# A change to a kernel

A Trainium2 kernel in raw Bass. Each change is traced through the code before it is run; then its result is given, and at the end why.

## The inputs

From the reference program:

~~~python
kernel_name = 'mk_macaron_d1_jaxref_r4_8e966c'
_drawn_inputs = setup_inputs
def setup_inputs(seed: int=0):
    np.random.seed(seed)
    _w = jnp.asarray
    def _L0_attn_setup():
        import jax, jax.numpy as jnp
        import numpy as np
        B, S, D, H = (4, 512, 256, 16)
        DK = D // H
        key = jax.random.key(seed)
        ks = jax.random.split(key, 5)
        scale = 1.0 / np.sqrt(D)
        x = jax.random.normal(ks[0], (B, S, D), dtype=jnp.float32)
        w_q = jax.random.normal(ks[1], (D, D), dtype=jnp.float32) * scale
        w_k = jax.random.normal(ks[2], (D, D), dtype=jnp.float32) * scale
        w_v = jax.random.normal(ks[3], (D, D), dtype=jnp.float32) * scale
        w_o = jax.random.normal(ks[4], (D, D), dtype=jnp.float32) * scale
        b_o = jnp.zeros((D,), dtype=jnp.float32)
        return {'x': x, 'w_q': w_q, 'w_k': w_k, 'w_v': w_v, 'w_o': w_o, 'b_o': b_o}
    _L0_attn_in = _L0_attn_setup()
    def _L0_ffn_setup():
        import jax, jax.numpy as jnp
        import numpy as np
        import math
        D_IN = 256
        FEATURES = (1024, 1024, 256)
        BATCH, SEQ = (8, 512)
        def _conn_dense(kernel_bool, x):
            w = jnp.where(kernel_bool, jnp.float32(1.0), jnp.float32(-1.0))
            return x @ w
        key = jax.random.key(seed)
        kx, kk0, kk1, kk2 = jax.random.split(key, 4)
        x = jax.random.normal(kx, (BATCH, SEQ, D_IN), dtype=jnp.float32)
        k0 = jax.random.randint(kk0, (2 * D_IN, FEATURES[0]), 0, 2).astype(jnp.bool_)
        k1 = jax.random.randint(kk1, (FEATURES[0], FEATURES[1]), 0, 2).astype(jnp.bool_)
        k2 = jax.random.randint(kk2, (FEATURES[1], FEATURES[2]), 0, 2).astype(jnp.bool_)
        s0 = jnp.asarray(1.0 / math.sqrt(2 * D_IN), dtype=jnp.float32)
        s1 = jnp.asarray(1.0 / math.sqrt(FEATURES[0]), dtype=jnp.float32)
        s2 = jnp.asarray(1.0 / math.sqrt(FEATURES[1]), dtype=jnp.float32)
        return {'x': x, 'k0': k0, 'k1': k1, 'k2': k2, 's0': s0, 's1': s1, 's2': s2}
    _L0_ffn_in = _L0_ffn_setup()
    _d = {'L0_attn_x': _L0_attn_in['x'], 'L0_attn_w_q': _L0_attn_in['w_q'], 'L0_attn_w_k': _L0_attn_in['w_k'], 'L0_attn_w_v': _L0_attn_in['w_v'], 'L0_attn_w_o': _L0_attn_in['w_o'], 'L0_attn_b_o': _L0_attn_in['b_o'], 'L0_ffn_k0': _L0_ffn_in['k0'], 'L0_ffn_k1': _L0_ffn_in['k1'], 'L0_ffn_k2': _L0_ffn_in['k2'], 'L0_ffn_s0': _L0_ffn_in['s0'], 'L0_ffn_s1': _L0_ffn_in['s1'], 'L0_ffn_s2': _L0_ffn_in['s2']}
    _x0 = _d['L0_attn_x']
    _d['L0_attn_x'] = jax.random.normal(jax.random.fold_in(jax.random.key(seed), 1), (2, 2048, 256), dtype=_x0.dtype)
    del _x0
    return _d
def setup_inputs(seed=0):
    import zlib
    import numpy as np
    out = dict(_drawn_inputs(seed))
    spreads = {'L0_attn_b_o': (0.0, 0.1)}
    factors = {}
    for name, (base, spread) in spreads.items():
        noise = np.random.default_rng([zlib.crc32(name.encode()), seed]).standard_normal(out[name].shape)
        drawn = base * np.exp(spread * noise) if base else spread * noise
        out[name] = jnp.asarray(drawn.astype(out[name].dtype))
    for name, factor in factors.items():
        out[name] = (out[name] * factor).astype(out[name].dtype)
    return out
~~~

## The kernel

This version passes the check below. Parts that the changes do not touch are left out, as marked.

~~~python
from contextlib import ExitStack
import concourse.bass as bass
from concourse import mybir
F32 = mybir.dt.float32
F16 = mybir.dt.float16
U8 = mybir.dt.uint8
U32 = mybir.dt.uint32
ALU = mybir.AluOpType
ACT = mybir.ActivationFunctionType
AX = mybir.AxisListType
RMAX = bass.bass_isa.ReduceOp.max
P = 128
BATCH, SEQ, D = 2, 2048, 256
HEADS, DK = 16, 16
HID = 1024
TOK = BATCH * SEQ
CH = 512
NCH = TOK // CH
TPC = CH // P
DT = D // P
HT = HID // P
EPS = 1e-5
X_SCALE = 2.0 ** 8
# ... lines 24 to 28 left out
MASK_A, MASK_B = 2.0 ** 15, -60000.0
# ... lines 30 to 32 left out
QCH = SEQ // CH
# ... lines 34 to 38 left out
ST_BANKS, P_SLOTS = 3, 4
# ... lines 40 to 44 left out
class LayerNormSems:
    def __init__(self, new):
        self.gate = new("gate")
        self.stat = new("stat")
        self.mv = new("mv")
        self.ve = new("ve")
        self.sd = new("sd")
        self.step = new("step")
        self.rstd = new("rstd")
        self.xn = new("xn")
class FfnSems:
    def __init__(self, new):
        self.t_ps = new("t_ps")
        self.xh = new("xh")
        self.xl = new("xl")
        self.l0_ps = new("l0_ps")
        self.l0_hi = new("l0_hi")
        self.l0_lo = new("l0_lo")
        self.l1_ps = new("l1_ps")
        self.l1_hi = new("l1_hi")
        self.l1_lo = new("l1_lo")
        self.l2_ps = new("l2_ps")
        self.res = new("res")
class PhaseASems:
    def __init__(self, new):
        self.x_in = new("x_in")
        self.k0_in = new("k0_in")
        self.k1_in = new("k1_in")
        self.k2_in = new("k2_in")
        self.w_in = new("w_in")
        self.s_in = new("s_in")
# ... lines 76 to 81 stand in the diff
        self.w0d = new("w0d")
        self.w0 = new("w0")
        self.w1 = new("w1")
        self.w2 = new("w2")
        self.wmax = new("wmax")
        self.wamax = new("wamax")
        self.wchain = new("wchain")
        self.wscale = new("wscale")
        self.wt_ps = new("wt_ps")
        self.wt = new("wt")
        self.t2_ps = new("t2_ps")
        self.x2_t = new("x2_t")
        self.qk_ps = new("qk_ps")
        self.qk_hi = new("qk_hi")
        self.qk_lo = new("qk_lo")
        self.v_ps = new("v_ps")
        self.v_ev = new("v_ev")
        self.qk_st = new("qk_st")
        self.v_st = new("v_st")
        self.gate = new("gate")
class PhaseBSems:
    def __init__(self, new):
        self.rows_zero = new("rows_zero")
        self.rows_const = new("rows_const")
        self.qk_in0 = new("qk_in0")
        self.qk_in1 = new("qk_in1")
        self.v_in0 = new("v_in0")
        self.v_in1 = new("v_in1")
        self.s_ready = new("s_ready")
        self.s_done = new("s_done")
        self.m_neg = new("m_neg")
# ... lines 113 to 115 left out
        self.st_ready = new("st_ready")
# ... lines 117 to 147 left out
class FfnBuffers:
    def __init__(self, sbuf, psum, sems):
        self.xh = sbuf("xh", [P, DT, CH], F16)
        self.xl = sbuf("xl", [P, DT, CH], F16)
        self.h1h = sbuf("h1h", [P, HT, CH], F16)
        self.h1l = sbuf("h1l", [P, HT, CH], F16)
        self.h2h = sbuf("h2h", [P, HT, CH], F16)
        self.h2l = sbuf("h2l", [P, HT, CH], F16)
        self.mm = psum("mm", [P, 4, CH])
        self.acc = psum("acc", [P, 2, 2 * D])
        self.tr = psum("tr", [P, DT, CH])
        self.sem = sems
def wait(eng, sem, value):
    if not isinstance(value, int) or value > 0:
        eng.wait_ge(sem, value)
def build(nc, x, w_q, w_k, w_v, w_o, b_o, k0, k1, k2, s0, s1, s2, out):
    x_chunks = x.rearrange("b (c t p) d -> (b c) p t d", t=TPC, p=P)
    out_chunks = out.rearrange("b (c t p) d -> (b c) p t d", t=TPC, p=P)
    qk_scr = nc.dram_tensor("qk_scr", (2, 2, BATCH * PAIRS * 2 * DK, SEQ), F16).ap()
    v_scr = nc.dram_tensor("v_scr", (BATCH * PAIRS, SEQ, 64), F32).ap()
    ctx_scr = nc.dram_tensor("ctx_scr", (BATCH * PAIRS, P, SEQ), F32).ap()
    with ExitStack() as top:
        def sbuf(stack, name, shape, dt):
            return stack.enter_context(nc.sbuf_tensor(name, shape, dt))
        def psum(stack, name, shape):
            return stack.enter_context(nc.psum_tensor(name, shape, F32))
        def sem(stack, prefix):
            return lambda name: stack.enter_context(nc.semaphore(prefix + name))
        x_res = sbuf(top, "x_res", [P, NCH * TPC, D], F32)
        w0 = sbuf(top, "w0", [P, DT, HID], F16)
        w1 = sbuf(top, "w1", [P, HT, HID], F16)
        w2 = sbuf(top, "w2", [P, HT, D], F16)
        w_t = sbuf(top, "w_t", [P, 4, DT, D], F32)
# ... lines 181 to 188 stand in the diff
        proj_in = sbuf(top, "proj_in", [P, DT, CH], F32)
        qk_buf = [sbuf(top, f"qk{u}", [P, 4, SEQ], F16) for u in range(2)]
        v_buf = [sbuf(top, f"v{u}", [P, QT, 64], F32) for u in range(2)]
        m_part = [sbuf(top, f"m_part{u}", [P, QT, 2, QCH], F32) for u in range(2)]
        m_neg = sbuf(top, "m_neg", [P, 2, TPC], F32)
        m_col = sbuf(top, "m_col", [P, 2, 2, TPC], F16)
        m_row = sbuf(top, "m_row", [4 * TPC, P], F16)
        HEAD_ROWS = (slice(0, 64), slice(64, 128))
        SHIFT_ROWS = (slice(64, 66), slice(0, 2))
        ALL_ROWS = (slice(0, 66), slice(0, 128))
        def load_pair(sp, u, pair):
            for h in range(2):
                for g in range(4):
                    rows = slice(h * 64 + g * DK, h * 64 + (g + 1) * DK)
                    src = bass.ds(pair * 2 * DK + h * DK, DK)
                    sp.dma_start(q_part(u, h, rows, slice(0, SEQ)), qk_scr[g // 2, 0, src, :]).then_inc(qk_in[u], 16)
                    sp.dma_start(k_part(u, h, rows, slice(0, SEQ)), qk_scr[g % 2, 1, src, :]).then_inc(qk_in[u], 16)
            sp.dma_start(v_buf[u][:, :, :], v_scr[bass.ds(pair, 1)].rearrange("o (t p) e -> p (o t) e", p=P)).then_inc(v_in[u], 16)
        def k_part(u, h, rows, cols):
            return qk_buf[u][rows, h, cols]
        def q_part(u, h, rows, cols):
            return qk_buf[u][rows, 2 + h, cols]
        ffn_memory = {}
        def ffn_sbuf(n, shape, dt):
            if n not in ffn_memory:
                ffn_memory[n] = sbuf(top, "ffn_" + n, shape, dt)
            return ffn_memory[n]
        def ffn_psum(n, shape):
            if n not in ffn_memory:
                ffn_memory[n] = psum(top, "ffn_" + n, shape)
            return ffn_memory[n]
        def x_tile(c, t):
# ... lines 221 to 223 left out
        def ln_buffers(name):
            return LayerNormBuffers(lambda n, shape, dt: sbuf(top, f"{name}_{n}", shape, dt), LayerNormSems(sem(top, name + "_")))
        def dve_ln_stats(ln, c):
# ... lines 227 to 233 left out
            nc.vector.tensor_scalar(ln.ve[:, :], ln.mv[:, :, 1], EPS, None, ALU.add).then_inc(ln.sem.ve, 1)
# ... lines 235 to 237 left out
        def dve_ln_finish(ln, c, xn_read):
# ... lines 239 to 241 left out
            nc.vector.tensor_tensor(ln.nt[:, :], ln.rs[:, :], ln.rs[:, :], ALU.mult).then_inc(ln.sem.step, 1)
            wait(nc.vector, ln.sem.step, c * 4 + 2)
            nc.vector.tensor_tensor(ln.sd[:, :], ln.nt[:, :], ln.ve[:, :], ALU.mult).then_inc(ln.sem.step, 1)
            wait(nc.vector, ln.sem.step, c * 4 + 3)
            nc.vector.tensor_scalar(ln.nt[:, :], ln.sd[:, :], -0.5, 1.5, ALU.mult, ALU.add).then_inc(ln.sem.step, 1)
            wait(nc.vector, ln.sem.step, c * 4 + 4)
            nc.vector.tensor_tensor(ln.rstd[:, :], ln.rs[:, :], ln.nt[:, :], ALU.mult).then_inc(ln.sem.rstd, 1)
            wait(nc.vector, ln.sem.rstd, c + 1)
            wait(nc.vector, xn_read, c)
            for t in range(TPC):
                ins = nc.vector.tensor_scalar(ln.xn[:, t, :], x_tile(c, t), ln.mv[:, t, 0:1], ln.rstd[:, t:t + 1],
                                              ALU.subtract, ALU.mult)
            ins.then_inc(ln.sem.xn, 1)
        def pe_transpose(ln, ps, done):
            for kt in range(DT):
                for t in range(TPC):
                    ins = nc.tensor.transpose(ps[:, kt, t * P:(t + 1) * P], ln.xn[:, t, kt * P:(kt + 1) * P], ident[:, :])
            ins.then_inc(done, 1)
        def ffn_buffers(name):
            return FfnBuffers(ffn_sbuf, ffn_psum, FfnSems(sem(top, name + "_")))
        def pe_l0(f, c, free):
            wait(nc.tensor, f.sem.xl, c + 1)
            for m in range(HT):
                free(m)
                for kt in range(DT):
                    for part in (f.xh, f.xl):
                        ins = nc.tensor.matmul(f.mm[:, m % 4, :], w0[:, kt, m * P:(m + 1) * P], part[:, kt, :],
                                               start=(kt == 0 and part is f.xh), stop=(kt == DT - 1 and part is f.xl))
                ins.then_inc(f.sem.l0_ps, 1)
        def pe_l1(f, c, ms, free, fill=None):
            for m in ms:
                free(m)
                for kt in range(HT):
                    if m == 0:
                        wait(nc.tensor, f.sem.l0_lo, c * HT + kt + 1)
                    for part in (f.h1h, f.h1l):
                        ins = nc.tensor.matmul(f.mm[:, m % 4, :], w1[:, kt, m * P:(m + 1) * P], part[:, kt, :],
                                               start=(kt == 0 and part is f.h1h), stop=(kt == HT - 1 and part is f.h1l))
                    if kt == HT - 1:
                        ins.then_inc(f.sem.l1_ps, 1)
                    if fill and kt % (HT // 2) == HT // 2 - 1:
                        fill()
        def pe_l2(f, c, free, fill=None):
            for t in range(TPC):
                if t % 2 == 0:
                    free(t // 2)
                for kt in range(HT):
                    if t == 0:
                        wait(nc.tensor, f.sem.l1_lo, c * HT + kt + 1)
                    for part in (f.h2h, f.h2l):
                        ins = nc.tensor.matmul(f.acc[:, t // 2, t % 2 * D:(t % 2 + 1) * D], part[:, kt, t * P:(t + 1) * P],
                                               w2[:, kt, :], start=(kt == 0 and part is f.h2h),
                                               stop=(kt == HT - 1 and part is f.h2l))
                if t % 2 == 1:
                    ins.then_inc(f.sem.l2_ps, 1)
# ... lines 297 to 302 left out
        def dve_x(f, c):
            wait(nc.vector, f.sem.xh, c + 1)
            for kt in range(DT):
                ins = nc.vector.scalar_tensor_tensor(out=f.xl[:, kt, :], in0=f.tr[:, kt, :], scalar=X_SCALE,
                                                     in1=f.xh[:, kt, :], op0=ALU.mult, op1=ALU.subtract)
            ins.then_inc(f.sem.xl, 1)
        def act_hidden(f, c, ms, layer):
            ps, hi, dst = ((f.sem.l0_ps, f.sem.l0_hi, f.h1h), (f.sem.l1_ps, f.sem.l1_hi, f.h2h))[layer]
            for m in ms:
# ... lines 312 to 317 left out
                nc.scalar.activation(dst[:, m, :], f.mm[:, m % 4, :], ACT.Relu).then_inc(hi, 1)
        def dve_hidden(f, c, ms, layer):
            hi, lo, src, dst = ((f.sem.l0_hi, f.sem.l0_lo, f.h1h, f.h1l), (f.sem.l1_hi, f.sem.l1_lo, f.h2h, f.h2l))[layer]
            for m in ms:
                wait(nc.vector, hi, c * HT + m + 1)
                nc.vector.scalar_tensor_tensor(out=dst[:, m, :], in0=f.mm[:, m % 4, :], scalar=0.0, in1=src[:, m, :],
                                               op0=ALU.max, op1=ALU.subtract).then_inc(lo, 1)
        def dve_residual(f, c, js=range(2)):
            for j in js:
                wait(nc.vector, f.sem.l2_ps, c * 2 + j + 1)
                nc.vector.scalar_tensor_tensor(out=x_tiles(c, 2 * j, 2), in0=f.acc[:, j, :], scalar=ffn_scale[:, 0:1],
                                               in1=x_tiles(c, 2 * j, 2), op0=ALU.mult, op1=ALU.add).then_inc(f.sem.res, 1)
        ln1, ln2, ln3 = ln_buffers("ln1"), ln_buffers("ln2"), ln_buffers("ln3")
        fa, fc = ffn_buffers("a"), ffn_buffers("c")
        sa, sb, sc = PhaseASems(sem(top, "a_")), PhaseBSems(sem(top, "b_")), PhaseCSems(sem(top, "c_"))
        qk_in, v_in = (sb.qk_in0, sb.qk_in1), (sb.v_in0, sb.v_in1)
        block = top.enter_context(nc.Block())
        ctx_in = qk_buf[0][:, 0:2, :].bitcast(F32).rearrange("p a (t n) -> p a t n", t=DT)
        wgt_in = qk_buf[0][:, 2:4, :].bitcast(F32).rearrange("p a (t n) -> p a t n", t=DT)
        def load_ctx(sp, b, i):
            for a in range(2):
                for hf in range(DT):
                    src = ctx_scr.rearrange("(b q) (h a e) n -> b a (q h) e n", b=BATCH, h=2, a=2)[
                        bass.ds(b, 1), a, hf * 8:(hf + 1) * 8, :, bass.ds(i * CH, CH)].rearrange("o g e n -> (o g) e n")
                    for dst, e in ((ctx_in, 0), (wgt_in, DK)):
                        sp.dma_start(dst[:, a, hf, :], src[:, e:e + DK, :]).then_inc(sc.ctx_in, 16)
        def pe_out_proj(pe, c, free):
            wait(pe, sc.ctx_n, c + 1)
            for t in range(TPC):
                if t % 2 == 0:
                    free(t // 2)
                for kt in range(DT):
                    ins = nc.tensor.matmul(fc.acc[:, t // 2, t % 2 * D:(t % 2 + 1) * D], proj_in[:, kt, t * P:(t + 1) * P],
                                           w_t[:, 3, kt, :], start=(kt == 0), stop=(kt == DT - 1))
                if t % 2 == 1:
                    ins.then_inc(sc.o_ps, 1)
        units = [("unit", t, r) for i in range(QCH) for t in range(TPC * i, TPC * i + TPC) for r in range(i + 1)]
        last_unit = {i: max(n for n, x in enumerate(units) if x[1] // TPC == i) for i in range(QCH)}
        def with_turns(lo, hi):
            seq = []
            for n in range(lo, hi):
# ... lines 359 to 367 left out
        def step_slots(s):
            i = chunk_of[s]
            out = []
            for par in range(2):
                kb = 2 * (s - first_step[i]) + par
                c0 = max(0, (kb - TPC * i) * P)
                if kb == 1 and i == 0:
                    c0 = 0
                for h in range(2):
                    out.append((kb, h, c0))
            return out
        def schedule(u, last):
            plan = [[] for _ in range(4 * STEPS)]
            work = [(u, x) for x in OWN] + [(1 - u, x) for x in AHEAD]
            for use, ((buf, x), point) in enumerate(zip(work, OWN_POINTS + AHEAD_POINTS)):
                if buf == u or not last:
                    plan[point].append((buf, x, use))
            return plan
        def diagonal(s):
            return chunk_of[s] * TPC <= step_slots(s)[0][0]
        body_steps = [(u, s) for u in range(BODY_PAIRS) for s in range(STEPS)]
        LOAD_STEP = AHEAD_POINTS[0] // 4
        OUT_PROJ_STEP = STEPS - 6
        EXPS, NSTEP = 4 * len(body_steps), len(body_steps)
        def bank(k):
            return 1 if k == EXPS - 1 else k % ST_BANKS
        def bank_free(k):
            return next(n for n in range(k - 1, k - EXPS, -1) if bank(n % EXPS) == bank(k)) + 1
        EARLY = [0] * 15 + [1] * 3 + [0]
        EARLY_T2 = 4
        slots = EARLY + [n % 2 for n in range(len(EARLY), len(AHEAD))]
        s_ps = (fa.tr, fa.acc)
        def pe_item(u, x, slot, done, cols):
            wait(nc.tensor, sb.s_done, done)
            if x[0] == "unit":
                _, t, r = x
                i = t // TPC
                w = CH if r < i else (t % TPC + 1) * P
                nc.tensor.sem_inc(sb.gate_pe, 1)
                for h in range(2):
# ... lines 408 to 416 stand in the diff
                                       start=True, stop=True)
            ins.then_inc(sb.s_ready, 1)
        def dve_item(u, x, use, slot, chunks):
            wait(nc.vector, sb.s_ready, use + 1)
            if x[0] == "unit":
                _, t, r = x
                i = t // TPC
                w = CH if r < i else (t % TPC + 1) * P
                nc.vector.tensor_reduce(m_part[u][:, t, :, r], s_ps[slot][:, :, 0:w], AX.X, ALU.max).then_inc(sb.s_done, 1)
                if units.index(x) == last_unit[i]:
                    wait(nc.vector, sb.s_done, use + 1)
                    nc.vector.tensor_reduce(m_neg.rearrange("p h t -> p t h"), m_part[u][:, i * TPC:(i + 1) * TPC, :, 0:i + 1], AX.X,
                                            ALU.max, negate=True).then_inc(sb.m_neg, 1)
                    wait(nc.vector, sb.m_neg, chunks + 1)
                    nc.vector.tensor_scalar(m_col[:, :, 0, :], m_neg[:, :, :], 1.0 / M_SCALE, None,
                                            ALU.mult).then_inc(sb.m_hi, 1)
                    wait(nc.vector, sb.m_hi, chunks + 1)
                    nc.vector.scalar_tensor_tensor(out=m_col[:, :, 1, :], in0=m_neg[:, :, :], scalar=1.0 / M_SCALE,
                                                   in1=m_col[:, :, 0, :], op0=ALU.mult, op1=ALU.subtract).then_inc(sb.m_cols, 1)
            else:
                wait(nc.vector, sb.rows_in, chunks * 32)
                nc.vector.tensor_copy(m_row[:, :], s_ps[slot][0:4 * TPC, 0, 0:P]).then_inc(sb.s_done, 1)
        def sp_rows(sp, u, i, use):
            wait(sp, sb.s_done, use + 1)
            for h in range(2):
                sp.dma_start(q_part(u, h, SHIFT_ROWS[h], slice(i * CH, (i + 1) * CH)),
                             m_row[2 * TPC * h:2 * TPC * (h + 1), :]).then_inc(sb.rows_in, 16)
        def pe_early(n):
            before = max([m + 1 for m in range(n) if slots[m] == slots[n]], default=0)
            pe_item(0, AHEAD[n], slots[n], before, AHEAD[n][1] + 1)
        def dve_early(n):
            dve_item(0, AHEAD[n], n, slots[n], AHEAD[n][1] if AHEAD[n][0] == "turn" else AHEAD[n][1] // TPC)
        with ExitStack() as st:
            k0_u8 = sbuf(st, "k0_u8", [P, 2 * DT, HID], U8)
            k1_u8 = sbuf(st, "k1_u8", [P, HT, HID], U8)
            k2_u8 = sbuf(st, "k2_u8", [P, HT, D], U8)
# ... lines 453 to 458 stand in the diff
            w0_mul = sbuf(st, "w0_mul", [P, 1], F32)
            w1_mul = sbuf(st, "w1_mul", [P, 1], F32)
            w1_add = sbuf(st, "w1_add", [P, 1], F32)
            w_max = sbuf(st, "w_max", [P, 2], F32)
            w_amax = sbuf(st, "w_amax", [P, 2], F32)
            w_lim = sbuf(st, "w_lim", [P, 2], F32)
            w_pow = sbuf(st, "w_pow", [P, 2], F32)
            w_inv = sbuf(st, "w_inv", [P, 2], F32)
            qk_hi = sbuf(st, "qk_hi", [P, 2 * DT, CH], F16)
            qk_lo = sbuf(st, "qk_lo", [P, 2 * DT, CH], F16)
            v_pad = sbuf(st, "v_pad", [P, TPC, HEADS, 32], F32)
            f = fa
            se = sa
            def pe_t1(c, first=False):
                wait(nc.tensor, ln1.sem.xn, c + 1)
                if first:
                    wait(nc.tensor, f.sem.xl, c)
                else:
                    wait(nc.tensor, se.x2_t, c - 1)
                pe_transpose(ln1, f.tr, f.sem.t_ps)
            def pe_t2(c, last=False):
                wait(nc.tensor, ln2.sem.xn, c + 1)
                if last:
                    wait(nc.tensor, sb.s_done, EARLY.index(1))
                else:
                    wait(nc.tensor, f.sem.xl, c + 2)
                pe_transpose(ln2, f.tr, se.t2_ps)
            def pe_qk(c, src, bank_free, fill=None):
                wait(nc.tensor, se.x2_t, c + 1)
                for j in range(2 * DT):
                    bank_free(j)
                    for kt in range(DT):
                        ins = nc.tensor.matmul(f.mm[:, j, :], w_t[:, j // DT, kt, j % DT * P:(j % DT + 1) * P],
                                               src[:, kt, :], start=(kt == 0), stop=(kt == DT - 1))
                    ins.then_inc(se.qk_ps, 1)
                    if fill:
                        fill()
            def pe_v(c, src, bank_free):
                for t in range(TPC):
                    if t % 2 == 0:
                        bank_free(t // 2)
                    for kt in range(DT):
                        ins = nc.tensor.matmul(f.acc[:, t // 2, t % 2 * D:(t % 2 + 1) * D], src[:, kt, t * P:(t + 1) * P],
                                               w_t[:, 2, kt, :], start=(kt == 0), stop=(kt == DT - 1))
                    if t % 2 == 1:
                        ins.then_inc(se.v_ps, 1)
            def act_x2(c, dst):
                wait(nc.scalar, se.t2_ps, c + 1)
                if dst is proj_in:
                    wait(nc.scalar, se.v_ps, c * 2)
                nc.scalar.activation(dst[:, :, :], f.tr[:, :, :], ACT.Copy).then_inc(se.x2_t, 1)
# ... lines 510 to 525 left out
            def dve_qk(c, js):
                for j in js:
                    wait(nc.vector, se.qk_hi, c * 4 + j + 1)
                    nc.vector.scalar_tensor_tensor(out=qk_lo[:, j, :], in0=f.mm[:, j, :],
                                                   scalar=qk_scale[:, j // DT:j // DT + 1], in1=qk_hi[:, j, :],
                                                   op0=ALU.mult, op1=ALU.subtract).then_inc(se.qk_lo, 1)
            @block.sync
            def _(sp):
                sp.dma_start(x_res[:, 0:TPC, :], x_chunks[0]).then_inc(se.x_in, 16)
                sp.dma_start(k0_u8[:, :, :], k0.rearrange("(t p) f -> p t f", p=P)).then_inc(se.k0_in, 16)
                for n, s in enumerate((s0, s1, s2)):
                    sp.dma_start(s_in[:, n:n + 1], s.rearrange("(a b) -> a b", a=1).to_broadcast([P, 1])).then_inc(se.s_in, 16)
                sp.dma_start(k1_u8[:, :, :], k1.rearrange("(t p) f -> p t f", p=P)).then_inc(se.k1_in, 16)
                for n, w in enumerate((w_q, w_k, w_v, w_o)):
# ... lines 540 to 545 left out
                                 x_chunks[bass.ds(c, 1)].rearrange("o p t d -> (o p) t d")).then_inc(se.x_in, 16)
                def store(b, i):
                    for n, part in enumerate((qk_hi, qk_lo)):
                        if n == 0:
                            wait(sp, se.qk_lo, b * (QCH * 4) + i * 4 + 4)
                        for j in range(2 * DT):
                            sp.dma_start(qk_scr[n, j // DT, b * D + j % DT * P:b * D + (j % DT + 1) * P, bass.ds(i * CH, CH)],
                                         part[:, j, :]).then_inc(se.qk_st, 16)
                    wait(sp, se.v_ev, b * (QCH * 2) + i * 2 + 2)
                    for t in range(TPC):
                        sp.dma_start(v_scr[b * PAIRS:(b + 1) * PAIRS, bass.ds(i * CH + t * P, P), :].rearrange("g p e -> p g e"),
                                     v_pad[:, t, :, :].rearrange("p (g h) e -> p g (h e)", h=2)).then_inc(se.v_st, 16)
                with sp.Fori(0, QCH) as i:
                    store(0, i)
                sp.wait_ge(se.qk_st, QCH * 128)
                sp.wait_ge(se.v_st, QCH * 64)
                sp.wait_ge(sb.rows_const, 4)
                load_pair(sp, 0, 0)
                with sp.Fori(0, QCH - 2) as i:
                    store(1, i)
                sp_rows(sp, 0, 0, AHEAD.index(("turn", 0)))
                store(1, QCH - 2)
                store(1, QCH - 1)
            @block.gpsimd
            def _(pool):
                nc.gpsimd.memset(ident[:, :], 0.0).then_inc(se.zero, 1)
                nc.gpsimd.memset(mask[:, :], 0.0).then_inc(se.zero, 1)
                nc.gpsimd.memset(v_pad[:, :, :, DK:32], 1.0).then_inc(se.vones, 1)
                pool.wait_ge(se.zero, 2)
                nc.gpsimd.affine_select(out=ident[:, :], in_=ident[:, :], compare_op=ALU.not_equal, fill=1.0, base=0,
                                        pattern=[[-1, P]], channel_multiplier=1).then_inc(se.consts, 1)
                nc.gpsimd.affine_select(out=mask[:, :], in_=mask[:, :], compare_op=ALU.is_ge, fill=MASK_B, base=0,
# ... lines 578 to 584 stand in the diff
                    rows = slice(hf * HT // 2, (hf + 1) * HT // 2)
                    nc.gpsimd.tensor_scalar(w1[:, rows, :], k1_u8[:, rows, :], w1_mul[:, 0:1], w1_add[:, 0:1],
                                            ALU.mult, ALU.add).then_inc(se.w1, 1)
                pool.wait_ge(se.wmax, 2)
                nc.gpsimd.partition_all_reduce(w_amax[:, :], w_max[:, :], P, RMAX).then_inc(se.wamax, 1)
                pool.wait_ge(se.wamax, 1)
                for u in range(2):
                    nc.gpsimd.memset(k_part(u, 0, SHIFT_ROWS[0], slice(0, SEQ)), M_SCALE).then_inc(sb.rows_const, 1)
                    nc.gpsimd.memset(k_part(u, 1, slice(0, 64), slice(0, SEQ)), 0.0).then_inc(sb.rows_zero, 1)
                    nc.gpsimd.memset(q_part(u, 1, slice(0, 64), slice(0, SEQ)), 0.0).then_inc(sb.rows_zero, 1)
# ... lines 595 to 600 stand in the diff
                    pool.sem_inc(sb.gate_pool, 1)
                    for t in range(TPC):
                        nc.gpsimd.tensor_tensor(x_tile(c, t), x_tile(c, t), bo_row[:, :], ALU.add).then_inc(sb.bo_add, 1)
            @block.vector
            def _(dve):
                dve.wait_ge(se.x_in, 16)
                dve_ln_stats(ln1, 0)
                dve.wait_ge(se.s_in, 48)
                nc.vector.tensor_scalar(sgn[:, :], s_in[:, :], 0.0, 2.0, ALU.is_ge, ALU.mult).then_inc(se.sgn, 1)
                dve.wait_ge(se.sgn, 1)
                nc.vector.tensor_scalar(s_abs[:, :], sgn[:, :], -1.0, None, ALU.add).then_inc(se.sgn, 1)
                dve.wait_ge(se.sgn, 2)
                nc.vector.tensor_scalar(w0_mul[:, :], s_abs[:, 0:1], 2.0 * W0_SCALE, None, ALU.mult).then_inc(se.sprep, 1)
                nc.vector.tensor_scalar(w1_mul[:, :], s_abs[:, 1:2], 2.0 * W1_SCALE, None, ALU.mult).then_inc(se.sprep, 1)
                nc.vector.tensor_scalar(w1_add[:, :], s_abs[:, 1:2], -W1_SCALE, None, ALU.mult).then_inc(se.sprep, 1)
                nc.vector.tensor_tensor(s_prod[:, :], s_abs[:, 0:2], s_in[:, 0:2], ALU.mult).then_inc(se.sgn, 1)
                dve_ln_finish(ln1, 0, f.sem.t_ps)
                dve.wait_ge(se.k0_in, 16)
                nc.vector.tensor_tensor(w_diff[:, :, :], k0_u8[:, 0:DT, :], k0_u8[:, DT:, :], ALU.subtract).then_inc(se.w0d, 1)
                dve.wait_ge(se.w0d, 1)
                dve.wait_ge(se.sprep, 1)
                nc.vector.tensor_scalar(w0[:, :, :], w_diff[:, :, :], w0_mul[:, 0:1], None, ALU.mult).then_inc(se.w0, 1)
                dve_x(f, 0)
                dve_hidden(f, 0, range(HT), 0)
                dve.wait_ge(se.sgn, 3)
                nc.vector.tensor_tensor(s_prod[:, 0:1], s_prod[:, 0:1], s_prod[:, 1:2], ALU.mult).then_inc(se.sgn, 1)
                dve.wait_ge(se.sgn, 4)
                nc.vector.tensor_scalar(ffn_scale[:, :], s_prod[:, 0:1], s_in[:, 2:3], 2.0 * FFN_UNSCALE,
                                        ALU.mult, ALU.mult).then_inc(se.sgn, 1)
                dve.wait_ge(se.k2_in, 16)
                nc.vector.tensor_scalar(w2[:, :, :], k2_u8[:, :, :], 2.0, -1.0, ALU.mult, ALU.add).then_inc(se.w2, 1)
# ... lines 632 to 645 left out
                nc.vector.tensor_scalar(exp_scale[:, :], w_pow[:, 0:1], w_pow[:, 1:2],
                                        DK ** -0.5 / QK_SCALE ** 2, ALU.mult, ALU.mult).then_inc(se.wscale, 1)
                dve.wait_ge(se.wchain, 3)
                nc.vector.tensor_scalar(qk_scale[:, :], w_inv[:, :], QK_SCALE, None, ALU.mult).then_inc(se.wscale, 1)
# ... lines 650 to 744 left out
            def _(pe):
                pe.wait_ge(se.consts, 2)
                pe_t1(0, first=True)
                pe.wait_ge(se.w_in, 64)
                for n in range(4):
                    for jt in range(DT):
                        for it in range(DT):
                            ins = nc.tensor.transpose(f.mm[:, n, it * D + jt * P:it * D + (jt + 1) * P],
                                                      w_in[:, n, jt, it * P:(it + 1) * P], ident[:, :])
                    ins.then_inc(se.wt_ps, 1)
# ... lines 755 to 771 left out
                            wait(pe, se.qk_lo, (c - 1) * 4 + m - 3)
                    return free
                def l2_free(c, first):
                    def free(j):
                        if first:
                            wait(pe, se.w2, 1)
                        else:
                            wait(pe, se.v_ev, (c - 1) * 2 + j + 1)
                    return free
                def qk_free(c):
                    return lambda j: wait(pe, f.sem.l1_lo, (c + 1) * HT + j + 1)
                def v_free(c):
                    return lambda j: wait(pe, f.sem.res, c * 2 + j + 1)
                def chunk(c, first=False):
                    pe_l1(f, c, range(0, 3), l1_free(c, first))
                    if not first:
                        pe_t2(c - 1)
                    pe_l1(f, c, range(3, 4), l1_free(c, first))
                    if not first:
                        pe_qk(c - 1, proj_in, qk_free(c - 1))
                        pe_v(c - 1, proj_in, v_free(c - 1))
                    pe_l1(f, c, range(4, 6), l1_free(c, first))
                    pe_t1(c + 1, first=first)
                    pe_l1(f, c, range(6, HT), l1_free(c, first))
                    pe_l2(f, c, l2_free(c, first))
                    pe_l0(f, c + 1, l0_free(c + 1))
                early = iter(range(len(EARLY)))
                def fill_early():
                    pe_early(next(early))
                pe_l0(f, 0, l0_free(0))
                pe.wait_ge(se.w1, 2)
                chunk(0, first=True)
# ... lines 804 to 809 stand in the diff
                wait(pe, sb.s_done, EARLY_T2)
                pe_t2(c - 1)
                pe_l1(f, c, range(3, 4), l1_free(c, True))
                wait(pe, se.x2_t, c)
                pe_l1(f, c, range(4, HT), l1_free(c, True), fill_early)
                pe_l2(f, c, v_free(c - 1), fill_early)
                pe_qk(c - 1, proj_in, lambda j: wait(pe, f.sem.l1_lo, c * HT + 5 + j))
                pe_t2(c, last=True)
                pe_v(c - 1, proj_in, v_free(c))
                wait(pe, se.v_ev, c * 2)
                pe_qk(c, proj_last, lambda j: wait(pe, se.qk_lo, (c - 1) * 4 + j + 1), fill_early)
                wait(pe, sb.s_done, len(EARLY) - 1)
                pe_v(c, proj_last, lambda j: None)
        with ExitStack() as st:
            probs = sbuf(st, "probs", [P, P_SLOTS, 4, CH], F32)
            ctx_out = sbuf(st, "ctx_out", [P, 2, CH], F32)
            st_ps = [fa.mm[:, n, :] for n in range(ST_BANKS)]
            ctx_ps = fa.mm[:, 3, :]
            se = sb
            ctx_st = (se.ctx_st0, se.ctx_st1)
            @block.sync
            def _(sp):
                def store(pair, n, i):
                    wait(sp, se.ctx_done, n + 1)
                    sp.dma_start(ctx_scr[bass.ds(pair, 1), :, i * CH:(i + 1) * CH].rearrange("o p n -> (o p) n"),
                                 ctx_out[:, i % 2, :]).then_inc(ctx_st[i % 2], 16)
                def body(it, last):
                    for u in range(BODY_PAIRS):
                        pair = it * BODY_PAIRS + u
                        base = pair * S_USES + len(AHEAD)
                        turns = [(b, x[1], use) for step in schedule(u, last and u == 1) for b, x, use in step if x[0] == "turn"]
                        order = [turns[0], "load", 0, 1, turns[1]] + turns[2:3] + [2] + turns[3:4] + [3]
# ... lines 842 to 866 left out
            def _(pool):
                def body(it):
                    for g, (u, s) in enumerate(body_steps):
# ... lines 870 to 872 left out
                        for par in range(2):
                            kb, _, c0 = step_slots(s)[2 * par]
                            w = (kb - TPC * i + 1) * P - c0
                            pool.wait_ge(se.exp_done, it * EXPS + 4 * g + 2 * par + 2)
                            pool.sem_inc(se.gate_pool, 1)
                            view = probs[:, g % P_SLOTS, 2 * par:2 * par + 2, c0:c0 + w]
                            nc.gpsimd.affine_select(out=view, in_=view, compare_op=ALU.is_ge, fill=0.0,
                                                    base=c0 - (kb - TPC * i) * P, pattern=[[0, 2], [1, w]],
# ... lines 881 to 900 left out
            def _(act):
                ends = [g + PV_LAG for g, (u, s) in enumerate(body_steps) if s + 1 == STEPS or chunk_of[s + 1] != chunk_of[s]]
                def body(it, first=False, last=False):
# ... lines 904 to 908 left out
                    for g, (u, s) in enumerate(body_steps):
                        for j, (kb, h, c0) in enumerate(step_slots(s)):
# ... lines 911 to 916 left out
                            wait(act, se.st_ready, it * EXPS + k + 1)
                            nc.scalar.activation(probs[:, g % P_SLOTS, j, c0:CH], st_ps[bank(k)][:, c0:CH], ACT.Exp,
                                                 scale=exp_scale[:, 0:1]).then_inc(se.exp_done, 1)
                            if j == PV_POINTS[s] and g in ends:
                                evacuate(ends.index(g))
                            if j == PV_POINTS[s] and g + NSTEP in ends and not first:
                                evacuate(ends.index(g + NSTEP), -1)
                    if last:
                        act_ln_sqrt(ln3, 0)
                        for n, g in enumerate(ends):
                            if g >= NSTEP:
                                evacuate(n)
                body(0, first=True)
                with act.Fori(1, BODIES - 1) as it:
                    body(it)
                body(BODIES - 1, last=True)
            @block.tensor
            def _(pe):
                def load_wait(u, it):
                    pe.wait_ge(qk_in[u], (it + 1) * 256)
                    pe.sem_inc(sb.gate_pe, 1)
                for n in range(len(EARLY), len(AHEAD)):
                    if n == len(EARLY):
                        pe.wait_ge(sa.v_ev, NCH * 2)
                    pe_early(n)
                pe.wait_ge(sa.qk_lo, NCH * 4)
                def body(it, first=False, last=False):
                    def scores(g, j):
                        u, s = body_steps[g]
                        i = chunk_of[s]
                        kb, h, c0 = step_slots(s)[j]
                        k = 4 * g + j
                        if j == 0 and s == first_step[i]:
# ... lines 950 to 957 stand in the diff
                        i = chunk_of[s]
                        start = s == first_step[i]
                        final = s + 1 == STEPS or chunk_of[s + 1] != i
                        if s == 0:
                            wait(pe, v_in[u], (it + 1) * 16)
                        if start:
                            wait(pe, se.ctx_done, pair * QCH + i)
                        if diagonal(s):
                            wait(pe, se.mask_done, pair * (QCH * TPC) + i * TPC + 2 * (s - first_step[i] - 2 * i) + 2)
                        wait(pe, se.exp_done, it * EXPS + (body * EXPS + 4 * g + 4))
                        for j, (kb, h, c0) in enumerate(step_slots(s)):
                            row = 32 * (2 * h + kb % 2)
                            ins = nc.tensor.matmul(ctx_ps[row:row + 32, c0:CH], v_buf[u][:, kb, h * 32:(h + 1) * 32],
                                                   probs[:, g % P_SLOTS, j, c0:CH], start=start, stop=final,
                                                   tile_position=(0, row))
                        ins.then_inc(se.pv_done, 1)
                    plans = [schedule(u, last and u == 1) for u in range(BODY_PAIRS)]
                    for g, (u, s) in enumerate(body_steps):
                        pair = it * BODY_PAIRS + u
                        if s == LOAD_STEP and not (last and u == 1):
                            load_wait(1 - u, it + u)
                        for j in range(4):
                            scores(g, j)
                            if j == PV_POINTS[s] and g >= PV_LAG:
                                products(g - PV_LAG)
                            elif j == PV_POINTS[s] and not first:
                                products(g - PV_LAG + NSTEP, -1)
                            for b, x, use in plans[u][4 * s + j]:
                                owner = pair if b == u else pair + 1
                                cols = owner * QCH + x[1] + 1 if x[0] == "turn" else None
                                pe_item(b, x, (len(AHEAD) + use) % 2, pair * S_USES + (len(AHEAD) + use - 1), cols)
# ... lines 989 to 998 left out
        with ExitStack() as st:
# ... lines 1000 to 1014 left out
            def _(dve):
                def normalize(c):
                    wait(dve, se.ctx_in, load_done(c))
                    dve.sem_inc(se.gate, 1)
                    nc.vector.tensor_tensor(wgt_in[:, 0, :, :], wgt_in[:, 0, :, :], wgt_in[:, 1, :, :], ALU.add).then_inc(se.wgt_sum, 1)
                    nc.vector.tensor_tensor(ctx_in[:, 0, :, :], ctx_in[:, 0, :, :], ctx_in[:, 1, :, :], ALU.add).then_inc(se.ctx_sum, 1)
# ... lines 1021 to 1025 left out
                    nc.vector.tensor_tensor(proj_in[:, :, :], ctx_in[:, 0, :, :], wgt_in[:, 0, :, :], ALU.mult).then_inc(se.ctx_n, 1)
                def add_attention(c):
                    for j in range(2):
                        wait(dve, se.o_ps, c * 2 + j + 1)
                        nc.vector.tensor_tensor(x_tiles(c, 2 * j, 2), f.acc[:, j, :], x_tiles(c, 2 * j, 2), ALU.add).then_inc(se.x2, 1)
# ... lines 1031 to 1138 left out
~~~

## The check

Each version is built for the chip and then run in the instruction-level simulator with its race detector on. The run must end, and the outputs must be finite and agree with the reference within bounds. A version can fail by a data race, a semaphore race, a deadlock, NaN or inf, wrong values, a read of memory that it has not written, or a refusal by the build. The simulator fills memory that was never written with NaN and refuses most reads of bytes that still belong to an earlier tile. The race detector takes semaphore waits and drains, with what follows from them, as order. Queue order serves between TensorE's matmuls and transposes, except in the row-tile case below; on another engine it does not order a compute instruction's write after an earlier compute instruction's read, whatever the distance. It also counts as data races, when nothing orders them, two engines on one PSUM bank and 32-partition quadrant, reads included; two matmuls from different row tiles of one tiling mode into one bank and quadrant; and two Pool instructions in which different Q7 cores both read or both write the same 16 partitions, the cores being counted from each operand's start partition. A wait on an engine's compute instruction covers its earlier compute instructions. Most reads of SBUF or PSUM bytes last written under another tensor's name are refused, padding included.

## Change 1, to the kernel above

~~~diff
--- before.py
+++ after.py
@@ -76,6 +76,7 @@
         self.bo_in = new("bo_in")
         self.zero = new("zero")
         self.consts = new("consts")
+        self.pick = new("pick")
         self.vones = new("vones")
         self.sgn = new("sgn")
         self.sprep = new("sprep")
@@ -181,8 +182,8 @@
         bo_row = sbuf(top, "bo_row", [P, D], F32)
         ident = sbuf(top, "ident", [P, P], F32)
         ident_h = sbuf(top, "ident_h", [P, P], F16)
-        ident_mask = sbuf(top, "ident_mask", [P, P], F16)
-        mask = sbuf(top, "mask", [P, P], F16)
+        pick_row = sbuf(top, "pick_row", [P, 2, P], F16)
+        mask_row = sbuf(top, "mask_row", [P, 2, P], F16)
         ffn_scale = sbuf(top, "ffn_scale", [P, 1], F32)
         qk_scale = sbuf(top, "qk_scale", [P, 2], F32)
         exp_scale = sbuf(top, "exp_scale", [P, 1], F32)
@@ -408,9 +409,10 @@
                     ins = nc.tensor.matmul(s_ps[slot][:, h, 0:w], q_part(u, h, HEAD_ROWS[h], slice(t * P, (t + 1) * P)),
                                            k_part(u, h, HEAD_ROWS[h], slice(r * CH, r * CH + w)), start=True, stop=(r < i))
                 if r == i:
-                    for h in range(2):
-                        ins = nc.tensor.matmul(s_ps[slot][:, h, w - P:w], ident_mask[:, :], mask[:, :],
-                                               start=False, stop=True)
+                    for hf in range(2):
+                        for h in range(2):
+                            ins = nc.tensor.matmul(s_ps[slot][:, h, w - P:w], pick_row[HEAD_ROWS[h], hf, :],
+                                                   mask_row[HEAD_ROWS[h], hf, :], start=False, stop=(hf == 1))
             else:
                 wait(nc.tensor, sb.m_cols, cols)
                 ins = nc.tensor.matmul(s_ps[slot][0:4 * TPC, 0, 0:P], m_col.rearrange("p h a t -> p (h a t)"), ident_h[:, :],
@@ -453,6 +455,7 @@
             w_in = sbuf(st, "w_in", [P, 4, DT, D], F32)
             w_diff = sbuf(st, "w_diff", [P, DT, HID], F16)
             s_in = sbuf(st, "s_in", [P, 3], F32)
+            mask = sbuf(st, "mask", [P, P], F16)
             sgn = sbuf(st, "sgn", [P, 3], F32)
             s_abs = sbuf(st, "s_abs", [P, 3], F32)
             s_prod = sbuf(st, "s_prod", [P, 2], F32)
@@ -578,7 +581,6 @@
                                         pattern=[[-1, P]], channel_multiplier=1).then_inc(se.consts, 1)
                 pool.wait_ge(se.consts, 2)
                 nc.gpsimd.tensor_copy(ident_h[:, :], ident[:, :]).then_inc(se.consts, 1)
-                nc.gpsimd.tensor_scalar(ident_mask[:, :], ident[:, :], MASK_A, 0.0, ALU.mult, ALU.add).then_inc(se.consts, 1)
                 pool.wait_ge(se.k1_in, 16)
                 pool.wait_ge(se.sprep, 3)
                 for hf in range(2):
@@ -595,6 +597,18 @@
                 pool.wait_ge(sb.rows_zero, 4)
                 for u in range(2):
                     nc.gpsimd.memset(k_part(u, 1, SHIFT_ROWS[1], slice(0, SEQ)), M_SCALE).then_inc(sb.rows_const, 1)
+                lo, hi = HEAD_ROWS
+                nc.gpsimd.memset(pick_row[:, :, :], 0.0).then_inc(se.pick, 1)
+                nc.gpsimd.memset(mask_row[:, :, :], 0.0).then_inc(se.pick, 1)
+                pool.wait_ge(se.pick, 2)
+                nc.gpsimd.memset(mask_row[hi, 0, 64:P], MASK_B).then_inc(se.pick, 1)
+                pool.wait_ge(se.pick, 3)
+                for n, (rows, hf, dst, src) in enumerate(((lo, 0, slice(0, P), slice(0, P)), (hi, 1, slice(0, P), slice(0, P)),
+                                                          (lo, 1, slice(64, P), slice(0, 64)), (hi, 0, slice(0, 64), slice(64, P)))):
+                    nc.gpsimd.tensor_scalar(pick_row[rows, hf, dst], ident[rows, src], MASK_A, 0.0, ALU.mult, ALU.add).then_inc(se.pick, 1)
+                    pool.wait_ge(se.pick, 2 * n + 4)
+                    nc.gpsimd.tensor_copy(mask_row[rows, hf, dst], mask[rows, src]).then_inc(se.pick, 1)
+                    pool.wait_ge(se.pick, 2 * n + 5)
                 pool.wait_ge(se.bo_in, 16)
                 with pool.Fori(0, NCH) as c:
                     pool.wait_ge(ln2.sem.xn, c + 1)
@@ -804,6 +818,7 @@
                 with pe.Fori(1, NCH - 1) as c:
                     chunk(c)
                 pe.wait_ge(qk_in[0], 256)
+                pe.wait_ge(se.pick, 11)
                 c = NCH - 1
                 pe_l1(f, c, range(0, 1), l1_free(c, True))
                 pe_l1(f, c, range(1, 3), l1_free(c, True), fill_early)
@@ -950,8 +965,11 @@
                             wait(pe, se.rows_in, (it * BODY_PAIRS + u) * (QCH * 32) + (i + 1) * 32)
                         wait(pe, se.exp_done, it * EXPS + bank_free(k))
                         rows = ALL_ROWS[h]
-                        nc.tensor.matmul(st_ps[bank(k)][:, c0:CH], k_part(u, h, rows, slice(kb * P, (kb + 1) * P)),
-                                         q_part(u, h, rows, slice(i * CH + c0, (i + 1) * CH)), start=True, stop=True).then_inc(se.st_ready, 1)
+                        for c in range(0, P, 32):
+                            ins = nc.tensor.matmul(st_ps[bank(k)][c:c + 32, c0:CH], k_part(u, h, rows, slice(kb * P + c, kb * P + c + 32)),
+                                                   q_part(u, h, rows, slice(i * CH + c0, (i + 1) * CH)), start=True, stop=True,
+                                                   tile_position=(0, c))
+                        ins.then_inc(se.st_ready, 1)
                     def products(g, body=0):
                         u, s = body_steps[g]
                         pair = it * BODY_PAIRS + (body * BODY_PAIRS + u)
~~~

### Trace

1. The hunks in order.
   - `PhaseASems` gains `pick`.
   - The top stack loses `ident_mask` and `mask` (256 B per partition each) and gains `pick_row` and `mask_row` ([P, 2, P] F16, 512 B each).
   - `pe_item`: two full-K mask matmuls become four with K=64, over `hf` and `h`, into `s_ps[slot][:, h, w - P:w]`.
   - Phase A's stack gains `mask` (256 B).
   - Pool loses the `ident_mask` write, which incremented `consts`.
   - Pool gains three memsets and four scalar/copy pairs on `pick`.
   - PE gains `pe.wait_ge(se.pick, 11)` before the last chunk.
   - `scores`: one matmul becomes four column tiles of 32 keys, with `st_ready` on the last.

2. Count of `pick`. The two full memsets give 2, and `pool.wait_ge(se.pick, 2)` is met. The `MASK_B` memset gives 3, waited. Trip n=0: scalar gives 4 (wait 4), copy gives 5 (wait 5). n=1: 6, 7. n=3: 10, 11, with waits 2*3+4=10 and 2*3+5=11. PE's 11 is the exact total. All increments come from Pool in one chain, so no other increment can meet a wait.

3. Does the Pool block race between Q7 cores? Operands on `hi` start at partition 64, so cores 0-3 handle 64-127, while the full memsets use cores 4-7 there. The `MASK_B` memset follows the wait for 2, and each later instruction follows a wait on its predecessor. Older full reads of `ident` (the `ident_h` copy, cores 4-7) precede the last `rows_zero` memset, and `pool.wait_ge(sb.rows_zero, 4)` covers them. The two `rows_const` memsets after it touch rows 0:2 on core 0, as does the following full memset. After the loop the wait for 11 stands before the `bo_row` adds. Every cross-core pair is ordered.

4. Do the mask halves reproduce the old product A * mask[m, n]? Output partition m is the query and the free index is the key, so with fill where key > query the mask is triangular. The `affine_select` line, with `compare_op=ALU.is_ge`, `base=0`, `pattern=[[-1, P]]` and `channel_multiplier=1`, fixes that sense.
   - h=0, hf=0: rows k=0..63 pick m=k, with `mask[lo, 0:128]`: output rows 0-63 right.
   - h=0, hf=1: `pick_row[k, 1, 64+k]`=A from `ident[k, k]`. `mask_row[k, 1, 64:128]`=`mask[k, 0:64]`, and columns 0-63 stay 0. Row 64+k needs 0 for keys below 64 and the small triangle above: equal.
   - h=1, hf=1: rows k=64..127 pick m=k with `mask[hi, :]`: rows 64-127.
   - h=1, hf=0: `pick_row[64+j, 0, j]`=A from `ident[64+j, 64+j]`. Keys 0-63 take `mask[64+j, 64+n]`, the small triangle; keys 64-127 take the `MASK_B` memset. Row j<64 masks all keys from 64 up: equal.
   Unpicked columns are memset to zero, and zero times a finite value adds nothing. -60000 is a multiple of 32, the fp16 spacing there, so memset and select agree. For w=128, 256, 384 or 512 the target is the last 128 columns, as before.

5. PSUM in the mask matmuls. `s_ps[slot]` is `fa.tr` or `fa.acc`, each two banks of 512 fp32, so h selects the bank. Score matmuls use `HEAD_ROWS[h]`, and the new ones use the same row tile for the same h. Does an interleaving of hf and h bring two row tiles into one bank? Order: (0,h0), (0,h1), (1,h0), (1,h1). Bank h only ever sees row tile h. Turn matmuls are full-K, another tiling mode. The score matmul has `start=True`, `stop=False` when r == i. The next two have start False, stopping on hf==1, and the bits of those columns are set by the score. `ins` ends as the last of four; the Trainium skill's TensorE page says matmuls complete in program order, so one `s_ready` increment on it suffices.

6. Who writes `pick_row` and `mask_row` before the first read? Both are memset in full, then filled. The first `pe_early` comes after `pe.wait_ge(se.pick, 11)`, and later items, phase B included, follow on the same queue. Operands are fp16 from SBUF with equal K of 64 and start 0 or 64.

7. The moved `mask`. Its name lives in phase A's stack, whose bytes phase B reuses for `probs` or `ctx_out`. Readers are now only the in-place select and the Pool copies, all complete at pick 11. ACT writes `probs` after `st_ready`, raised by PE after that wait; `ctx_out` follows from PE products. The old writer sequence (memset, zero wait 2, select, consts wait 2) precedes the copies. No printed reader of `ident_mask` survives.

8. The removed `consts` increment leaves 3 instead of 4. Printed waits are for 2 on Pool and on PE. Readers of `ident_h` on PE are ordered through `qk_in[0]` 256, SP's `rows_const` wait of 4, and Pool's earlier instructions. A wait for 4 in left-out lines cannot be ruled out, but none is printed.

9. Could the new PE wait hang? Pool's block comes after waits for `zero`, `consts`, `k1_in`, `sprep`, `wmax`, `wamax` and `rows_zero`, and itself waits only on its own `pick`. It stands before the `bo_in` wait and the `ln2` loop, and after the `rows_const` increments that SP needs. Pool depends on nothing PE does after the new wait, so there is no cycle.

10. `scores` splitting. For c=0, 32, 64, 96: lhsT is K rows by 32 keys starting at `kb * P + c`, output `[c:c + 32, c0:CH]`, tile (0, c). With K=66 (h=0) or 128 (h=1) a tile is 128 rows high and starts at row 0. `products` already uses position (0, row) with 32 columns. The output start partition equals the column tile, as the skill's TensorE page requires. All four share row tile 0 and write disjoint quadrants, which may share a bank. Each `start=True` clears only its own quadrant, per the skill's PSUM page. Together they cover 128 keys and the same columns. The bank-free wait stands before the loop, and `st_ready` goes up once per k, keeping `it * EXPS + k + 1`. The local name `c` does not collide with `c0`.

11. Space. The top stack grows 512 B and phase A 768 B in total. Main printed tensors: about 162,560 B on top with three `xn` buffers, and 43,008 B in phase A, or 205,568 B, plus roughly 2.7 KB of small ones. That is under about 208 KiB by more than 4 KB. The layer-norm shapes are in left-out lines, so the exact total cannot be formed; even a separate 4,096 B `proj_last` would still fit. PSUM is unchanged at eight banks.

12. Weighing. No fault emerged. The riskiest new access is the PE read of the half-built rows in `pe_item`, closed by `pe.wait_ge(se.pick, 11)`. Next come the cross-core Pool writes, closed by the wait after each step. Remaining risk lies in space and in unseen `consts` waits. The forecast is a pass.

Verdict before the run: it passes the check (chance of passing: 87 in 100).

### Result

The version passed the check. It also gave the right result on a Trainium2 chip.

## Why change 1 passed

A near version failed with a data race:

~~~text
RaceCondition: Serialization hazard (Pool instruction with Q7 core 4 writing SBUF partitions 64-79 then Pool instruction with Q7 core 0 writing SBUF partitions 64-79): the earlier instruction is Pool instruction #11 and engine Pool is only synchronized with Pool instructions through #10 when the current instruction issues; two Q7 cores both reading, or both writing, the same 16 SBUF partitions at the same time can corrupt data and hang the Pool engine (seen on trn2 hardware). Make the Pool engine wait for the earlier instruction's completion before it issues the current one.
Earlier instruction:
[cut]
~~~

From that version to this one (the hunks that bear on the fault; one other is left out):

~~~diff
--- before.py
+++ after.py
@@ -582,16 +582,4 @@
                 pool.wait_ge(se.consts, 2)
                 nc.gpsimd.tensor_copy(ident_h[:, :], ident[:, :]).then_inc(se.consts, 1)
-                lo, hi = HEAD_ROWS
-                nc.gpsimd.memset(pick_row[lo, 1, 0:64], 0.0).then_inc(se.pick, 1)
-                nc.gpsimd.memset(pick_row[hi, 0, 64:P], 0.0).then_inc(se.pick, 1)
-                nc.gpsimd.memset(mask_row[lo, 1, 0:64], 0.0).then_inc(se.pick, 1)
-                nc.gpsimd.memset(mask_row[hi, 0, 64:P], MASK_B).then_inc(se.pick, 1)
-                for hf, rows in enumerate(HEAD_ROWS):
-                    nc.gpsimd.tensor_scalar(pick_row[rows, hf, :], ident[rows, :], MASK_A, 0.0, ALU.mult, ALU.add).then_inc(se.pick, 1)
-                    nc.gpsimd.tensor_copy(mask_row[rows, hf, :], mask[rows, :]).then_inc(se.pick, 1)
-                nc.gpsimd.tensor_scalar(pick_row[lo, 1, 64:P], ident[lo, 0:64], MASK_A, 0.0, ALU.mult, ALU.add).then_inc(se.pick, 1)
-                nc.gpsimd.tensor_scalar(pick_row[hi, 0, 0:64], ident[hi, 64:P], MASK_A, 0.0, ALU.mult, ALU.add).then_inc(se.pick, 1)
-                nc.gpsimd.tensor_copy(mask_row[lo, 1, 64:P], mask[lo, 0:64]).then_inc(se.pick, 1)
-                nc.gpsimd.tensor_copy(mask_row[hi, 0, 0:64], mask[hi, 64:P]).then_inc(se.pick, 1)
                 pool.wait_ge(se.k1_in, 16)
                 pool.wait_ge(se.sprep, 3)
@@ -610,4 +598,16 @@
                 for u in range(2):
                     nc.gpsimd.memset(k_part(u, 1, SHIFT_ROWS[1], slice(0, SEQ)), M_SCALE).then_inc(sb.rows_const, 1)
+                lo, hi = HEAD_ROWS
+                nc.gpsimd.memset(pick_row[:, :, :], 0.0).then_inc(se.pick, 1)
+                nc.gpsimd.memset(mask_row[:, :, :], 0.0).then_inc(se.pick, 1)
+                pool.wait_ge(se.pick, 2)
+                nc.gpsimd.memset(mask_row[hi, 0, 64:P], MASK_B).then_inc(se.pick, 1)
+                pool.wait_ge(se.pick, 3)
+                for n, (rows, hf, dst, src) in enumerate(((lo, 0, slice(0, P), slice(0, P)), (hi, 1, slice(0, P), slice(0, P)),
+                                                          (lo, 1, slice(64, P), slice(0, 64)), (hi, 0, slice(0, 64), slice(64, P)))):
+                    nc.gpsimd.tensor_scalar(pick_row[rows, hf, dst], ident[rows, src], MASK_A, 0.0, ALU.mult, ALU.add).then_inc(se.pick, 1)
+                    pool.wait_ge(se.pick, 2 * n + 4)
+                    nc.gpsimd.tensor_copy(mask_row[rows, hf, dst], mask[rows, src]).then_inc(se.pick, 1)
+                    pool.wait_ge(se.pick, 2 * n + 5)
                 pool.wait_ge(se.bo_in, 16)
                 with pool.Fori(0, NCH) as c:
~~~

The change could most easily have broken in the new Pool block. Its operands on `hi` start at partition 64, and a Pool instruction's Q7 cores are counted from its operand's start partition, so core 0 writes partitions 64-79 there. An instruction over all partitions writes the same ones with core 4. The message states the rule: the Pool engine must wait for the earlier instruction's completion before it issues the later one.

The passing version does so. The full memsets of `pick_row` and `mask_row` are followed by `pool.wait_ge(se.pick, 2)` before `nc.gpsimd.memset(mask_row[hi, 0, 64:P], MASK_B)`, and each step after that waits for its predecessor.

The near version put its block directly after `nc.gpsimd.tensor_copy(ident_h[:, :], ident[:, :])`, with no wait between. That copy writes 64-79 with core 4, and `nc.gpsimd.memset(pick_row[hi, 0, 64:P], 0.0)` writes them with core 0. The message gives no names, only that Pool is synchronized through #10 and that #11 is the earlier write. The last wait before the block, `pool.wait_ge(se.consts, 2)`, covers the work through the second select. The copy comes next, and it is the only full-height write between that wait and the block, which fits #11. The buffers differ, yet the shared partitions are enough. The moved block also follows `pool.wait_ge(sb.rows_zero, 4)`, which covers the older full-height copy.

The trace in hindsight. Step 3 decided it: it counts the cores from partition 64 and names the waits for 2, for each predecessor and for `rows_zero`. Its "full memsets use cores 4-7 there" matches the message's core 4 against core 0. The `pick` count recomputes to 2 + 1 + 8 = 11. The printed top-stack growth is 2*512 - 2*256 = 512 B, and 768 B with phase A's `mask`. One sentence of step 9 is too wide: "Pool depends on nothing PE does after the new wait" does not hold for Pool's later loop, whose `pool.wait_ge(ln2.sem.xn, c + 1)` for the last chunk needs a layer norm that follows PE's last FFN chunk. Pool's work up to `pick` 11 is free of PE's later work, and that is enough to rule out a cycle. Step 11 rested on left-out shapes and step 8 on possible unseen `consts` waits; the pass settles both, as the build fitted and nothing hung. The chip run gave the right result, so the row coverage in step 4 and the column tiles in step 10 held there too.

To carry over. When Pool instructions with operands starting at partition 64 are added beside full-height ones, count the Q7 cores from each operand's start and check for a completion wait between the two, even when they touch different buffers.
